# A change to a kernel

A Trainium2 kernel in raw Bass. Each change is traced through the code before it is run; then its result is given, and at the end why.

## The inputs

From the reference program:

~~~python
kernel_name = 'mk_recurrent_d2_jaxref_r8_ea4c8f'
~~~

The reference program's inputs, by name, type and shape:

~~~text
L0_attn_x: float32 [16, 256, 128]
L0_attn_w_qkv: float32 [384, 128]
L0_attn_b_qkv: float32 [384]
L0_attn_w_o: float32 [128, 128]
L0_attn_b_o: float32 [128]
L0_ffn_centroids: float32 [8, 128]
L0_ffn_ln_g: float32 [128]
L0_ffn_ln_b: float32 [128]
L0_ffn_w1: float32 [8, 128, 512]
L0_ffn_b1: float32 [8, 512]
L0_ffn_w2: float32 [8, 512, 128]
L0_ffn_b2: float32 [8, 128]
L1_attn_Wq: float32 [8, 8]
L1_attn_Wk: float32 [8, 8]
L1_attn_Wv: float32 [8, 8]
L1_ffn_Wg: float32 [128, 8]
L1_ffn_W1: float32 [8, 128, 256]
L1_ffn_b1: float32 [8, 256]
L1_ffn_W2: float32 [8, 256, 128]
L1_ffn_b2: float32 [8, 128]
~~~

## The kernel

This version passes the check below. Parts that the changes do not touch are left out, as marked.

~~~python
from contextlib import ExitStack
import numpy as np
import concourse.bass as bass
from concourse import mybir
F32, BF16, F16 = mybir.dt.float32, mybir.dt.bfloat16, mybir.dt.float16
I32, U32, U16 = mybir.dt.int32, mybir.dt.uint32, mybir.dt.uint16
ALU, ACT, AX = mybir.AluOpType, mybir.ActivationFunctionType, mybir.AxisListType
P = 128
B, S, D = 16, 256, 128
H, HD = 16, 8
TOK = B * S
NT = TOK // P
GT = 4
GN = GT * P
NG = NT // GT
E0, F0 = 8, 512
CAP = TOK // E0
E1, H1 = 8, 256
EPS = 1e-5
REP = 16
ROUNDS = 4
# ... lines 22 to 31 stand in the diff
    j = (p % REP).astype(np.float64)
    cols = [j * STEPS[0] * HALF] + [(j * STEPS[r] - DONE[r]) * HALF for r in range(1, ROUNDS)]
    cols += [j * STEPS[0]] + [j * STEPS[r] - DONE[r] for r in range(1, ROUNDS)]
    first = (p % REP == 0)[:, None]
    earlier = first & (p[:, None] // REP < p[None, :] // REP)
    low = np.tril(np.ones((E1, E1)), -1)[None].repeat(P, 0)
    return {
        "c_ident": np.eye(P, dtype=np.float32),
# ... lines 40 to 47 left out
class Chain:
    def __init__(self, engine, sem):
        self.engine, self.sem, self.base, self.n = engine, sem, 0, 0
    def link(self, ins):
        ins.then_inc(self.sem, 1)
        self.n += 1
        self.engine.wait_ge(self.sem, self.base + self.n)
# ... lines 55 to 59 left out
def flat(ap):
    return ap.rearrange("p a n -> p (a n)")
def two_layers(nc, a, out):
    with ExitStack() as ctx:
        def sb(name, shape, dt=F32):
            return ctx.enter_context(nc.sbuf_tensor(name, shape, dt))
# ... lines 66 to 81 stand in the diff
        v_all = sb("v_all", [P, NT, D])
        arena = sb("arena", [P, 12288])
        STACKS_END = STACK * 2 * H * S // 2
# ... lines 85 to 92 stand in the diff
        xT, zT = pool_tile[:, 0:2, :], pool_tile[:, 2:4, :]
        qkf = pool_tile[:, 4:8, :].rearrange("p (a w) n -> p a w n", a=2)
        probs = pool_tile
        parts = parts_sb[:, :].rearrange("p (a i w n) -> p a i w n", a=2, i=3, w=2)
        sT = s_all[0:E0, :, :].rearrange("p t d -> p (t d)")
        v_b = sb("v_b", [P, 2, 2, H, 32])
        o_b = sb("o_b", [P, 2, 4, S])
# ... lines 100 to 107 left out
        cnt = sb("cnt", [P, 3], F16)
        junk16 = sb("junk16", [P, REP])
        st = sb("st", [P, 6])
        T, L, BASE, DIG, QUOTA = (st[:, i:i + 1] for i in range(5))
        eidT = sb("eidT", [P, NT])
        hot = sb("hot", [P, E0, NT], F16)
        key_f, key_h = khi[:, 0:S], khi[:, S:2 * S].bitcast(U16).rearrange("p (w f) -> p w f", w=2)
        tot, posa = khi[:, 0:E0 * NT], khi[:, E0 * NT:2 * E0 * NT]
# ... lines 116 to 122 stand in the diff
        def carve(start, *shape):
            n = int(np.prod(shape))
            names = "abcd"[:len(shape)]
            dims = {c: k for c, k in zip(names, shape)}
            return arena[:, start:start + n].rearrange(f"p ({' '.join(names)}) -> p {' '.join(names)}", **dims)
        w1e, w2e = carve(0, 2, F0), carve(1024, 2, 4, D)
        zl, nT = carve(2048, 2, GT, D), carve(3072, 2, GN)
        hT, ho = carve(4096, 2, 4, GN), carve(8192, 2, GT, D)
        b1e, b2e = carve(9216, 2, 4), carve(9224, 2, D)
        xT_all, w1m, w2m = carve(0, NG, GN), carve(4096, E1, H1), carve(6144, E1, 2, D)
        hm, vsum = carve(8192, 2, 2, GN), carve(10240, B, D)
# ... lines 134 to 140 stand in the diff
        ds = late[:, 0:NT * H].rearrange("p (t h) -> p t h", t=NT)
        gl = late[:, 512:512 + NT * E1].rearrange("p (t e) -> p t e", t=NT)
        scm = late[:, 768:768 + 2 * GT * E1].rearrange("p (a t e) -> p a t e", a=2, t=GT)
        scT = late[0:E1, 1024:1024 + 2 * GN].rearrange("p (a n) -> p a n", a=2)
        small = sb("small", [P, NT])
        hmax = sb("hmax", [P, 2 * H])
        pairs = pool_tile[:, 0:4, :].rearrange("p a n -> p (a n)").rearrange("p (t e f) -> p t e f", t=NT, e=E1)
        pairs2 = pool_tile[:, 4:8, :].rearrange("p a n -> p (a n)").rearrange("p (t e f) -> p t e f", t=NT, e=E1)
        x1T = pool_tile[:, 0:2, :]
        acc, gate = xst, zst
# ... lines 151 to 161 stand in the diff
        v_ready, lt_ready, lt_free = sem("v_ready"), sem("lt_ready"), sem("lt_free")
        pv_done, pv_free = sem("pv_done"), sem("pv_free")
        cnt_ready, cnt_sum, fin_ready, fin_sum = sem("cnt_ready"), sem("cnt_sum"), sem("fin_ready"), sem("fin_sum")
        ot_done, vals_ready, vt_done, vt_evac = sem("ot_done"), sem("vals_ready"), sem("vt_done"), sem("vt_evac")
        s_done, s_evac = sem("s_done"), sem("s_evac")
        eid_ready, eid_tr, hot_ready, pos_mm = sem("eid_ready"), sem("eid_tr"), sem("hot_ready"), sem("pos_mm")
        z_ready, pos_ready, scattered, gathered = sem("z_ready"), sem("pos_ready"), sem("scattered"), sem("gathered")
        e_in = [sem("e_in0"), sem("e_in1")]
# ... lines 170 to 177 stand in the diff
            sem("lg_ready"), sem("exp_done"), sem("vrhs_ready"), sem("vs_mm"), sem("vs_evac"))
        sct_in, sct_done, sct_evac, b2_done = sem("sct_in"), sem("sct_done"), sem("sct_evac"), sem("b2_done")
        hm_done, hm_evac, ym_done, ym_free = sem("hm_done"), sem("hm_evac"), sem("ym_done"), sem("ym_free")
        acc_ready, gate_done, out_ready, stored = sem("acc_ready"), sem("gate_done"), sem("out_ready"), sem("stored")
        x_t = a["x"].rearrange("(n p) d -> p n d", p=P)
        out_t = out.rearrange("(n p) d -> p n d", p=P)
# ... lines 184 to 203 stand in the diff
        SEARCH_LINKS = 35
        def hold(engine, semaphore, value):
            if not isinstance(value, int):
                value = engine.to_reg(value)
                engine.wait_ge(w_in, W_ALL)
            engine.wait_ge(semaphore, value)
        block = ctx.enter_context(nc.Block())
        @block.sync
# ... lines 212 to 232 stand in the diff
            sp.dma_start(d_score, sT).then_inc(score_out, 16)
            sp.wait_ge(score_out, 16)
            sp.dma_start(key_f, d_score.rearrange("e (c f) -> (e c) f", f=S)).then_inc(score_in, 16)
            for n in range(1, 4):
                hold(sp, stack_in, HALF_LOAD * n)
                load_half(n // 2, n // 2, n % 2)
# ... lines 239 to 241 left out
            for g in range(NG):
                for w in range(2):
                    src = d_keys[w].rearrange("(e g c) f -> g e (c f)", e=E0, g=NG)[g:g + 1, 0:E0 - 1, :]
                    sp.dma_start(keys[g * REP:(g + 1) * REP, w, :, :],
                                 src.broadcast_to([REP, E0 - 1, GN])).then_inc(keys_in, 16)
            def put_max(b, slot):
                hold(sp, nm_evac, b + 1)
                for part in range(2):
                    sp.dma_start(stacks[MROW + part:MROW + part + 1, slot, 0, :, :].rearrange(
                        "p h (c q) -> p (h c) q", c=2), nmT[32 * part:32 * part + 32, :]).then_inc(nm_in, 16)
# ... lines 252 to 265 left out
            def load_expert(e, par):
                sp.dma_start(w1e[:, par], flat(a["w1"][:, bass.ds(e, 1), :])).then_inc(e_in[par], 16)
                sp.dma_start(w2e[:, par].rearrange("p t n -> p (t n)"),
                             flat(a["w2"][:, bass.ds(e, 1), :])).then_inc(e_in[par], 16)
                sp.dma_start(b1e[:, par], flat(a["b1"][:, bass.ds(e, 1), :])).then_inc(e_in[par], 16)
                sp.dma_start(b2e[:, par], a["b2"][bass.ds(e, 1), :].broadcast_to([P, D])).then_inc(e_in[par], 16)
                sp.dma_start(zl[:, par], sorted_t[:, bass.ds(e * GT, GT), :]).then_inc(e_in[par], 16)
            sp.wait_ge(lt_ready, H * B)
            sp.wait_ge(scattered, 16 * NT)
            load_expert(0, 0)
            load_expert(1, 1)
            sp.sem_inc(ffn_out, 32)
            def next_expert(e, par, more):
                hold(sp, y_evac, e + 3)
                hold(sp, ffn_out, (e + 2) * 16)
                sp.dma_start(ffn_t[:, bass.ds(e * GT, GT), :], ho[:, par]).then_inc(ffn_out, 16)
# ... lines 282 to 288 left out
            sp.wait_ge(y_evac, E0 + 2)
            sp.wait_ge(ffn_out, 16 * (E0 + 2))
            sp.dma_start(w1m.rearrange("p e n -> p (e n)"), a["w1m"]).then_inc(m_in, 16)
            sp.dma_start(w2m.rearrange("p e t n -> p (e t n)"), a["w2m"]).then_inc(m_in, 16)
            sp.sem_inc(stored, 32)
            with sp.Fori(0, ROUNDS_A) as i:
                for par in range(2):
                    g = i * 2 + par
                    hold(sp, out_ready, g + 1)
                    hold(sp, stored, (g + 2) * 16)
                    sp.dma_start(out_t[:, bass.ds(g * GT, GT), :], outs[:, par]).then_inc(stored, 16)
            sp.wait_ge(stored, 16 * (NG + 2))
# ... lines 301 to 327 stand in the diff
                    "p k (h d) -> p k h d", h=H)).then_inc(v_ready, 1)
            gp.wait_ge(zeroed, 1)
            gp.wait_ge(v_evac, NG + 1)
            with gp.Fori(0, B // 2) as i:
                for par in range(2):
                    copy_v(i * 2 + par, par)
            gp.wait_ge(z_ready, 1)
            gp.wait_ge(pos_ready, 1)
            for t in range(NT):
                gp.indirect_dma_start(d_sorted, bass.IndirectOffsetOnAxis(ap=pos[:, t:t + 1], axis=0),
                                      routed[:, t, :], None).then_inc(scattered, 16)
            gp.wait_ge(ffn_out, 16 * (E0 + 2))
            for t in range(NT):
# ... lines 341 to 348 stand in the diff
                    hold(gp, x1_evac, g + 1)
# ... lines 350 to 370 stand in the diff
                act.wait_ge(pv_done, m + 9)
                if quad == 0:
                    act.wait_ge(ot_done, m // 4 + 1)
                nc.scalar.activation(o_b[:, par, quad, :], bank[PV][:, 0:S], ACT.Copy).then_inc(pv_free, 1)
            def turn_vals(b):
# ... lines 376 to 379 left out
            def batch(b, par, before):
                for quad in range(4):
                    act.wait_ge(pv_done, b * 4 + quad + 7)
                    for h in range(quad * 4, quad * 4 + 4):
                        act.wait_ge(lt_ready, b * H + h + 1)
                        nc.scalar.activation(probs[:, h % 8, :], bank[LT[h % 2]][:, :], ACT.Exp,
                                             scale=float(HD) ** -0.5).then_inc(lt_free, 1)
# ... lines 387 to 399 left out
            act.sem_inc(h_evac, 2)
            def turn_z(e, par):
                act.wait_ge(zt_done, e + 1)
                nc.scalar.activation(nT[:, par], bank[0][:, :], ACT.Identity, bias=ln_gb[:, 1:2],
                                     scale=ln_gb[:, 0:1]).then_inc(nt_ready, 1)
            def expert(e, par, more):
                for ft in range(4):
                    act.wait_ge(h_done, e * 4 + ft + 1)
                    nc.scalar.activation(hT[:, par, ft, :], bank[1 + ft % 2][:, :], ACT.Gelu_apprx_tanh,
                                         bias=b1e[:, par, ft:ft + 1]).then_inc(h_evac, 1)
# ... lines 410 to 412 left out
            with act.Fori(0, E0 // 2 - 1) as i:
                for par in range(2):
                    expert(i * 2 + par, par, True)
            expert(E0 - 2, 0, True)
            expert(E0 - 1, 1, False)
            with act.Fori(0, NG) as g:
# ... lines 419 to 424 stand in the diff
                    act.wait_ge(tr1_done, g + 3)
                    act.wait_ge(x1_copied, g + 1)
                    for c in range(2):
                        ins = nc.scalar.activation(x1T[:, par, c * S:(c + 1) * S], bank[0][:, c * S:(c + 1) * S],
                                                   ACT.Copy, accum_out=xsum[:, bass.ds(g * 2 + c, 1)])
# ... lines 430 to 433 left out
            nc.scalar.activation(ds, ds, ACT.Exp, scale=float(D) ** -0.5).then_inc(exp_done, 1)
            for r in range(B // 4):
                act.wait_ge(vs_mm, 4 * (r + 1))
                nc.scalar.activation(vsum[:, r * 4:(r + 1) * 4, :].rearrange("p c n -> p (c n)"),
                                     bank[3 + r % 2][:, :], ACT.Copy).then_inc(vs_evac, 1)
            act.sem_inc(hm_evac, 2)
            act.sem_inc(gate_done, 2)
            with act.Fori(0, ROUNDS_A) as i:
                for par in range(2):
                    g = i * 2 + par
                    act.wait_ge(sct_done, g + 1)
                    nc.scalar.activation(scT[:, par, :], bank[6][0:E1, :], ACT.Copy).then_inc(sct_evac, 1)
                    for e in range(E1):
                        act.wait_ge(hm_done, (g * E1 + e) + 1)
                        act.wait_ge(ym_done, (g * E1 + e) + 1)
                        for t in range(2):
                            ins = nc.scalar.activation(hm[:, e % 2, t, :], bank[2 * (e % 2) + t][:, :], ACT.Relu,
                                                       bias=b1m[:, e, t:t + 1])
                        ins.then_inc(hm_evac, 1)
                    act.wait_ge(acc_ready, g + 1)
                    nc.scalar.activation(gate[:, par], acc[:, par], ACT.Silu).then_inc(gate_done, 1)
        @block.tensor
        def _(pe):
# ... lines 457 to 480 stand in the diff
            pe.wait_ge(v_evac, NG + 1)
            def max_unit(b, slot, u):
                if u % 8 == 0:
                    pe.wait_ge(stack_in, (2 * b + u // 8 + 1) * HALF_LOAD)
                pe.wait_ge(mx_free, b * 16 + u + 1)
# ... lines 486 to 491 left out
            def logits(b, slot, h):
                pe.wait_ge(lt_free, b * H + h + 1)
# ... lines 494 to 531 left out
            def turn_max(b):
                pe.wait_ge(nm_ready, b + 1)
                turn(bank[CNT][:, :].bitcast(BF16)[:, P:2 * P], nm[:, :], ident_b[:, :]).then_inc(nm_tr, 1)
            def batch(b, par, before, ahead, half=None, e=None):
                pe.wait_ge(nm_in, (b + 1) * 32)
                for h in range(H):
# ... lines 538 to 556 left out
                    if half == 1 and h == 14:
                        pe.wait_ge(fin_ready, e + 1)
                        mm(bank[CNT][:, 0:1], nge[:, :], cnt[:, 1:2], start=True, stop=False)
                        mm(bank[CNT][:, 0:1], neq[:, :], cnt[:, 2:3], start=False, stop=True).then_inc(fin_sum, 1)
# ... lines 561 to 576 left out
            mm(bank[1][:, 0:E0 * NT], ones_h[:, 0:P], hot_f, start=True, stop=True).then_inc(pos_mm, 1)
# ... lines 578 to 610 left out
            mm(bank[6][:, P:2 * P], wqkv8[:, 2, :], wqkv8[:, 3, :], start=True, stop=True).then_inc(w8_done, 1)
            pe.sem_inc(tr1_done, 2)
            pe.wait_ge(w8_evac, 2)
# ... lines 614 to 639 left out
            pe.wait_ge(m_in, 32)
            pe.sem_inc(ym_done, 2)
            with pe.Fori(0, ROUNDS_A) as i:
                for par in range(2):
# ... lines 644 to 648 left out
                    def hidden(e):
                        pe.wait_ge(hm_evac, g * E1 + e + 1)
# ... lines 651 to 660 left out
                    for e in range(E1):
                        if e + 1 < E1:
                            hidden(e + 1)
                        pe.wait_ge(hm_evac, g * E1 + e + 3)
                        pe.wait_ge(ym_free, g * E1 + e + 1)
# ... lines 666 to 671 left out
        def _(dve):
# ... lines 673 to 679 left out
            dve.sem_inc(v_evac, 1)
            dve.sem_inc(split_done, 2)
            def statistics():
                s6 = [stat6[:, :, k] for k in range(6)]
                ch.link(v.tensor_tensor(mean[:, :], s6[1], s6[4], ALU.add))
                ch.link(v.tensor_scalar(mean[:, :], mean[:, :], 0.5, None, ALU.mult))
                ch.link(v.tensor_tensor(rstd2[:, :], s6[1], s6[4], ALU.subtract))
                ch.link(v.tensor_tensor(rstd2[:, :], rstd2[:, :], rstd2[:, :], ALU.mult))
# ... lines 688 to 729 stand in the diff
                dve.wait_ge(mx_ready, b * 16 + u + 1)
                hp, qt = u // 2, u % 2
                return v.tensor_reduce(mx[:, 2 * hp:2 * hp + 2, qt],
                                       bank[MX[u % 2]][:, :].rearrange("p (h k) -> p h k", h=2),
                                       AX.X, ALU.max).then_inc(mx_free, 1)
            def split_max(b):
# ... lines 736 to 738 left out
                v.scalar_tensor_tensor(lo, mx_f, -1.0, hi, ALU.mult,
                                       ALU.subtract).then_inc(nm_ready, 1)
# ... lines 741 to 744 left out
            def values(b):
                dve.wait_ge(ot_done, b + 3)
                for qt in range(2):
                    o = bank[TR[qt]][:, :].rearrange("p (h n) -> p h n", n=32)
                    ins = v.reciprocal(rec[:, qt, :], o[:, :, HD])
                ch.link(ins)
                for qt in range(2):
                    o = bank[TR[qt]][:, :].rearrange("p (h n) -> p h n", n=32)
                    ins = v.tensor_tensor(vals[:, qt, :].rearrange("p (h n) -> p h n", n=HD), o[:, :, 0:HD],
                                          rec[:, qt, :].unsqueeze(2).broadcast_to([P, H, HD]), ALU.mult)
                ins.then_inc(vals_ready, 1)
# ... lines 756 to 774 left out
            def try_thresholds(half):
                src = (khi, key2)[half]
# ... lines 777 to 802 left out
            def make_keys():
                dve.wait_ge(score_in, 16)
# ... lines 805 to 835 left out
            dve.wait_ge(keys_in, 16 * 2 * NG)
# ... lines 837 to 841 left out
            v.sem_inc(eid_ready, 1)
# ... lines 843 to 851 left out
            v.tensor_tensor(routed[:, :, :], xn_all[:, :, :], rstd2[:, :].unsqueeze(2).broadcast_to([P, NT, D]),
                            ALU.mult).then_inc(z_ready, 1)
# ... lines 854 to 863 left out
            dve.sem_inc(y_evac, 2)
            def expert(e, par):
                dve.wait_ge(y_done, e + 1)
                dve.wait_ge(ffn_out, (e + 1) * 16)
                v.tensor_tensor(ho[:, par], bank[3 + par][:, :].rearrange("p (t n) -> p t n", t=GT),
                                b2e[:, par].unsqueeze(1).broadcast_to([P, GT, D]), ALU.add).then_inc(y_evac, 1)
# ... lines 870 to 872 left out
            dve.wait_ge(w8_done, 1)
            v.tensor_tensor(bd_a[:, :], bank[6][:, 0:P], block_mask[:, :], ALU.mult).then_inc(w8_evac, 1)
            v.tensor_tensor(bd_v[:, :], bank[6][:, P:2 * P], block_mask[:, :], ALU.mult).then_inc(w8_evac, 1)
            dve.wait_ge(gathered, 16 * NT)
            with dve.Fori(0, NG) as g:
                at = bass.ds(g * GT, GT)
                v.tensor_tensor(routed[:, at, :], routed[:, at, :], xn_all[:, at, :], ALU.add).then_inc(gin_ready, 1)
            with dve.Fori(0, NG) as g:
                at = bass.ds(g * GT, GT)
                ch.loop(g, 2)
                dve.wait_ge(silu_done, g + 1)
                ch.link(v.tensor_tensor(s_all[:, at, :], s_all[:, at, :], routed[:, at, :], ALU.mult))
                ch.link(v.tensor_tensor(x_all[:, at, :], x_all[:, at, :], s_all[:, at, :], ALU.add))
                for t in range(GT):
                    one = bass.ds(g * GT + t, 1)
                    ins = v.bn_stats(flat(stat6[:, one, :]), flat(x_all[:, one, :]))
# ... lines 889 to 896 stand in the diff
                for par in range(2):
                    g = i * 2 + par
                    at = bass.ds(g * GT, GT)
                    dve.wait_ge(tr1_done, g + 1)
                    for t in range(GT):
                        one = bass.ds(g * GT + t, 1)
                        ins = v.tensor_scalar(xst[:, par, t, :], flat(x_all[:, one, :]), mean[:, one], rstd[:, one],
# ... lines 904 to 913 left out
            dve.wait_ge(x1_copied, NG + 2)
# ... lines 915 to 924 left out
            v.tensor_tensor(gl, gl, small[:, :].unsqueeze(2).broadcast_to([P, NT, E1]),
                            ALU.subtract).then_inc(lg_ready, 1)
# ... lines 927 to 931 left out
            v.tensor_tensor(ds4, ds4, wide, ALU.subtract).then_inc(lg_ready, 1)
# ... lines 933 to 942 left out
            for c in range(B):
                if c >= 2:
                    dve.wait_ge(vs_mm, c - 1)
                else:
                    dve.wait_ge(x1_evac, NG)
                v.tensor_scalar(vrhs[:, c % 2, :], bd_v[:, :], xsum[:, c:c + 1], None, ALU.mult).then_inc(vrhs_ready, 1)
            dve.sem_inc(ym_free, 2)
            with dve.Fori(0, ROUNDS_A) as i:
                ch.loop(i, 6)
                for par in range(2):
                    g = i * 2 + par
                    at = bass.ds(g * GT, GT)
                    v.tensor_copy(scm[:, par], gl[:, at, :]).then_inc(sct_in, 1)
# ... lines 956 to 958 left out
                    for e in range(E1):
                        dve.wait_ge(ym_done, g * E1 + e + 3)
# ... lines 961 to 964 left out
                        dve.wait_ge(ym_free, g * E1 + e + 3)
                    v.sem_inc(acc_ready, 1)
                    dve.wait_ge(vs_evac, B // 4)
                    dve.wait_ge(stored, (g + 1) * 16)
                    for c in range(2):
                        pr = ds[:, bass.ds((g * 2 + c) * 2, 2), :].unsqueeze(3).broadcast_to([P, 2, H, HD])
                        vs = vsum[:, bass.ds(g * 2 + c, 1), :].broadcast_to([P, 2, D]).rearrange(
                            "p f (h n) -> p f h n", n=HD)
                        ins = v.tensor_tensor(outs[:, par, 2 * c:2 * c + 2, :].rearrange("p f (h n) -> p f h n", n=HD),
                                              pr, vs, ALU.mult)
                    ch.link(ins)
                    dve.wait_ge(gate_done, g + 3)
# ... lines 977 to 985 stand in the diff
    a = {k: np.asarray(t) for k, t in inputs.items()}
    w = a["L0_attn_w_qkv"].reshape(H, 3, HD, D)
    bias = a["L0_attn_b_qkv"].reshape(H, 3, HD)
    rep = lambda m: np.tile(m, (1, H))
    lay = {
# ... lines 991 to 999 stand in the diff
        "b2": a["L0_ffn_b2"],
        "w8": np.concatenate([rep(a["L1_attn_Wq"]), rep(a["L1_attn_Wk"]), rep(a["L1_attn_Wv"]),
                              rep(np.eye(HD, dtype=np.float32))], 1),
        "w_g": a["L1_ffn_Wg"],
        "w1m": a["L1_ffn_W1"].transpose(1, 0, 2).reshape(D, E1 * H1),
        "b1m": a["L1_ffn_b1"].reshape(E1, 2, P).transpose(2, 0, 1).reshape(P, 2 * E1),
        "w2m": a["L1_ffn_W2"].reshape(E1, 2, P, D).transpose(2, 0, 1, 3).reshape(P, E1 * 2 * D),
# ... lines 1007 to 1012 stand in the diff
        t = np.ascontiguousarray(lay[name])
        arrays[f"in_{name}"] = t
        aps[name] = nc.dram_tensor(f"in_{name}", t.shape, mybir.dt.from_np(t.dtype), kind="ExternalInput").ap()
    out = nc.dram_tensor("out_0", (TOK, D), F32, kind="ExternalOutput").ap()
    two_layers(nc, aps, out)
    got = run_bass_kernel_spmd(nc, [arrays], core_ids=[0])
    return got.results[0]["out_0"].reshape(B, S, D)
~~~

## The check

Each version is built for the chip and then run in the instruction-level simulator with its race detector on. The run must end, and the outputs must be finite and agree with the reference within bounds. A version can fail by a data race, a semaphore race, a deadlock, NaN or inf, wrong values, a read of memory that it has not written, or a refusal by the build. The simulator fills memory that was never written with NaN and refuses most reads of bytes that still belong to an earlier tile. The race detector takes semaphore waits and drains, with what follows from them, as order. Queue order serves between TensorE's matmuls and transposes, except in the row-tile case below; on another engine it does not order a compute instruction's write after an earlier compute instruction's read, whatever the distance. It also counts as data races, when nothing orders them, two engines on one PSUM bank and 32-partition quadrant, reads included; two matmuls from different row tiles of one tiling mode into one bank and quadrant; and two Pool instructions in which different Q7 cores both read or both write the same 16 partitions, the cores being counted from each operand's start partition. A wait on an engine's compute instruction covers its earlier compute instructions. Most reads of SBUF or PSUM bytes last written under another tensor's name are refused, padding included.

## Change 1, to the kernel above

~~~diff
--- before.py
+++ after.py
@@ -22,10 +22,12 @@
 HALF = 65536.0
 STEPS = [float(REP ** (ROUNDS - 1 - r)) for r in range(ROUNDS)]
 DONE = [sum(STEPS[:r]) for r in range(ROUNDS + 1)]
-SLOTS_Q = (0, 0, 0, 1, 1, 2)
-SLOTS_K = (0, 1, 2, 0, 1, 0)
+RUNS = ((0, 3), (3, 2), (5, 1))
 KROWS = 96
 MROW = 96
+PACK = {"c_ident": P, "c_block": P, "c_thr": 2 * ROUNDS, "c_low": E1 * E1, "w_q": P, "w_k": P, "w_v": P, "w_o": P,
+        "cent": E0, "b_qk": 2, "ln_gb": 2, "w_g": E1, "b1m": 2 * E1}
+PACK_H = {"c_pick": REP, "c_nge": P, "c_neq": P, "c_tri": P}
 STACK = 2
 def host_constants():
     p = np.arange(P)
@@ -66,16 +68,18 @@
         def sem(name):
             return ctx.enter_context(nc.semaphore(name))
         bank = [ctx.enter_context(nc.psum_tensor(f"bank{i}", [P, 512], F32)) for i in range(8)]
-        ident, block_mask = sb("ident", [P, P]), sb("block_mask", [P, P])
+        pack, pack_h = sb("pack", [P, sum(PACK.values())]), sb("pack_h", [P, sum(PACK_H.values())], F16)
+        def packed(tile, widths, name):
+            start = sum(list(widths.values())[:list(widths).index(name)])
+            return tile[:, start:start + widths[name]]
+        ident, block_mask, thr, low_f, w_q, w_k, w_v, w_o, cent, b_qk, ln_gb, w_g, b1m_f = (
+            packed(pack, PACK, n) for n in PACK)
+        pick, nge, neq, tri = (packed(pack_h, PACK_H, n) for n in PACK_H)
+        low = low_f.rearrange("p (a b) -> p a b", a=E1)
+        b1m = b1m_f.rearrange("p (e t) -> p e t", e=E1)
         ident_b, ident_h = sb("ident_b", [P, P], BF16), sb("ident_h", [P, P], F16)
-        thr = sb("thr", [P, 2 * ROUNDS])
-        pick, nge = sb("pick", [P, REP], F16), sb("nge", [P, P], F16)
-        neq, tri = sb("neq", [P, P], F16), sb("tri", [P, P], F16)
-        low = sb("low", [P, E1, E1])
         ones_h, ones_f = sb("ones_h", [P, GN], F16), sb("ones_f", [P, P])
-        w_q, w_k, w_v, w_o = (sb(n, [P, P]) for n in ("w_q", "w_k", "w_v", "w_o"))
-        b_qk, b_v, b_o = sb("b_qk", [P, 2]), sb("b_v", [P, P]), sb("b_o", [P, P])
-        cent, ln_gb = sb("cent", [P, E0]), sb("ln_gb", [P, 2])
+        b_v, b_o = sb("b_v", [P, P]), sb("b_o", [P, P])
         x_all = sb("x_all", [P, NT, D])
         xn_all = sb("xn_all", [P, NT, D])
         s_all = sb("s_all", [P, NT, D])
@@ -85,8 +89,9 @@
         stacks = arena[:, 0:STACKS_END].bitcast(BF16).rearrange("p (s w h t) -> p s w h t", s=STACK, w=2, h=H)
         keys = sb("keys", [P, 2, E0 - 1, GN], U16)
         stat6, mean, var = sb("stat6", [P, NT, 6]), sb("mean", [P, NT]), sb("var", [P, NT])
-        tmp_s, rstd, rstd2, zscale = (sb(n, [P, NT]) for n in ("tmp_s", "rstd", "rstd2", "zscale"))
-        half_neg = sb("half_neg", [P, NT])
+        rstd2 = sb("rstd2", [P, NT])
+        squares, roots_all, scales = (sb(n, [P, 2 * NT]) for n in ("squares", "roots_all", "scales"))
+        roots, rstd, zscale = roots_all[:, :], scales[:, 0:NT], scales[:, NT:2 * NT]
         xst, zst = sb("xst", [P, 2, GT, D]), sb("zst", [P, 2, GT, D])
         parts_sb = sb("parts_sb", [P, 2 * 3 * 2 * 512], BF16)
         pool_tile = sb("pool_tile", [P, 8, 512])
@@ -116,7 +121,7 @@
         pos_f, pos = sb("pos_f", [P, NT]), sb("pos", [P, NT], I32)
         def dram(name, shape, dt=F32):
             return nc.dram_tensor(name, shape, dt).ap()
-        d_parts = dram("d_parts", [3, 2, P, TOK], BF16)
+        d_parts = dram("d_parts", [2, 3 * HD, H, TOK], BF16)
         d_score = dram("d_score", [E0, TOK])
         d_keys = dram("d_keys", [2, E0 * REP, S], U16)
         d_sorted, d_ffn = dram("d_sorted", [TOK, D]), dram("d_ffn", [TOK, D])
@@ -134,7 +139,7 @@
         routed = v_all
         wqkv8 = sb("wqkv8", [8, 4, D])
         bd_a, bd_v = sb("bd_a", [P, P]), sb("bd_v", [P, P])
-        w_g, b1m, b2m = sb("w_g", [P, E1]), sb("b1m", [P, E1, 2]), sb("b2m", [E1, D])
+        b2m = sb("b2m", [E1, D])
         xsum = sb("xsum", [P, B])
         vrhs = sb("vrhs", [P, 2, D])
         late = o_b[:, :, :, :].rearrange("p a b n -> p (a b n)")
@@ -151,11 +156,12 @@
         outs = pool_tile[:, 4:8, :].rearrange("p a (t d) -> p a t d", t=GT)
         x_in = [sem(f"x_in{g}") for g in range(NG)]
         w_in, chain_s, pool_s = sem("w_in"), sem("dve_chain"), sem("pool_chain")
-        idents, zeroed, var_ok, rstd_ok = sem("idents"), sem("zeroed"), sem("var_ok"), sem("rstd_ok")
+        idents, zeroed, var_ok, root_ok = sem("idents"), sem("zeroed"), sem("var_ok"), sem("root_ok")
         st_ready, xn_copied, tr_done, t_evac = sem("st_ready"), sem("xn_copied"), sem("tr_done"), sem("t_evac")
         proj_done, qk_evac, v_evac, sc_evac = sem("proj_done"), sem("qk_evac"), sem("v_evac"), sem("sc_evac")
-        part1, rest1, part2, split_done = sem("part1"), sem("rest1"), sem("part2"), sem("split_done")
-        parts_out, score_out, score_in = sem("parts_out"), sem("score_out"), sem("score_in")
+        rest1, part2, split_done = sem("rest1"), sem("part2"), sem("split_done")
+        parts_out = [sem("parts_out0"), sem("parts_out1")]
+        score_out, score_in = sem("score_out"), sem("score_in")
         key_ready, key_out, keys_in = sem("key_ready"), sem("key_out"), sem("keys_in")
         stack_in, mx_ready, mx_free = sem("stack_in"), sem("mx_ready"), sem("mx_free")
         nm_ready, nm_tr, nm_evac, nm_in = sem("nm_ready"), sem("nm_tr"), sem("nm_evac"), sem("nm_in")
@@ -170,8 +176,8 @@
         zt_done, nt_ready, h_done, h_evac = sem("zt_done"), sem("nt_ready"), sem("h_done"), sem("h_evac")
         y_done, y_evac, ffn_out = sem("y_done"), sem("y_evac"), sem("ffn_out")
         gin_ready, silu_done = sem("gin_ready"), sem("silu_done")
-        m_in, var1_ok, rstd1_ok, w8_done, w8_evac = (
-            sem("m_in"), sem("var1_ok"), sem("rstd1_ok"), sem("w8_done"), sem("w8_evac"))
+        m_in, var1_ok, root1_ok, w8_done, w8_evac = (
+            sem("m_in"), sem("var1_ok"), sem("root1_ok"), sem("w8_done"), sem("w8_evac"))
         st1_ready, tr1_done, x1_evac, x1_copied = sem("st1_ready"), sem("tr1_done"), sem("x1_evac"), sem("x1_copied")
         yg_done, yg_evac = sem("yg_done"), sem("yg_evac")
         lg_ready, exp_done, vrhs_ready, vs_mm, vs_evac = (
@@ -184,20 +190,16 @@
         sorted_t = d_sorted.rearrange("(n p) d -> p n d", p=P)
         ffn_t = d_ffn.rearrange("(n p) d -> p n d", p=P)
         first_loads = [
-            (ident[:, :], a["c_ident"]), (block_mask[:, :], a["c_block"]), (thr[:, :], a["c_thr"]),
-            (pick[:, :], a["c_pick"]), (nge[:, :], a["c_nge"]), (neq[:, :], a["c_neq"]), (tri[:, :], a["c_tri"]),
-            (low[:, :, :].rearrange("p a b -> p (a b)"), a["c_low"]),
-            (w_q[:, :], a["w_q"]), (w_k[:, :], a["w_k"]), (w_v[:, :], a["w_v"]), (w_o[:, :], a["w_o"]),
-            (cent[:, :], a["cent"]), (b_qk[:, 0:1], a["b_q"]), (b_qk[:, 1:2], a["b_k"]),
-            (ln_gb[:, 0:1], a["ln_g"]), (ln_gb[:, 1:2], a["ln_b"]),
-            (b_v[:, :], a["b_v"].broadcast_to([P, P])), (b_o[:, :], a["b_o"].broadcast_to([P, P])),
-            (w_g[:, :], a["w_g"]), (b1m[:, :, :].rearrange("p e t -> p (e t)"), a["b1m"]), (b2m[:, :], a["b2m"]),
+            (pack[:, :], a["pack"]), (b_v[:, :], a["b_v"].broadcast_to([P, P])), (pack_h[:, :], a["pack_h"]),
+            (b_o[:, :], a["b_o"].broadcast_to([P, P])), (b2m[:, :], a["b2m"]),
             (wqkv8[:, :, :].rearrange("p a n -> p (a n)"), a["w8"]),
         ]
         W_ALL = 16 * len(first_loads)
-        HALF_LOAD = 16 * (len(SLOTS_Q) + len(SLOTS_K))
+        HALF_LOAD = 16 * 2 * len(RUNS)
+        PARTS_STORE = 16 * 3 * 2
         ROUNDS_A = NG // 2
         PAIRS = (B - 2) // 2
+        TX, TZ = (0, 6), (1, 7)
         LT, MX, PV, CNT, TR = (2, 3), (0, 1), 4, 5, (6, 7)
         UNITS = [range(-(-h * 16 // 12), min(16, -(-(h + 1) * 16 // 12))) for h in range(H)]
         E_LOADS = 16 * 5
@@ -212,21 +214,24 @@
         def _(sp):
             for g in range(NG):
                 sp.dma_start(x_all[:, g * GT:(g + 1) * GT, :], x_t[:, g * GT:(g + 1) * GT, :]).then_inc(x_in[g], 16)
-            sp.sem_inc(parts_out, 32)
             with sp.Fori(0, ROUNDS_A) as i:
                 for par in range(2):
-                    g = i * 2 + par
-                    hold(sp, split_done, g + 3)
-                    hold(sp, parts_out, (g + 2) * 16)
-                    sp.dma_start(d_parts[:, :, :, bass.ds(g * GN, GN)].rearrange("i w p n -> p (i w) n"),
-                                 parts[:, par].rearrange("p i w n -> p (i w) n")).then_inc(parts_out, 16)
-            sp.wait_ge(parts_out, 16 * (NG + 2))
+                    hold(sp, split_done, i * 2 + par + 3)
+                    for part in range(3):
+                        for w in range(2):
+                            block_row = (part, 2 - part)[w] * HD
+                            sp.dma_start(d_parts[w, block_row:block_row + HD, :, bass.ds((i * 2 + par) * GN, GN)]
+                                         .rearrange("d h t -> h d t"),
+                                         parts[:, par, part, w, :]).then_inc(parts_out[par], 16)
+            for par in range(2):
+                sp.wait_ge(parts_out[par], PARTS_STORE * ROUNDS_A)
             def load_half(b, slot, half):
                 hs = slice(half * H // 2, (half + 1) * H // 2)
-                for w, slots in ((0, SLOTS_Q), (1, SLOTS_K)):
-                    for s, part in enumerate(slots):
-                        src = d_parts[part, w].rearrange("(h d) t -> d h t", d=HD)[:, hs, bass.ds(b * S, S)]
-                        sp.dma_start(stacks[s * HD:(s + 1) * HD, slot, w, hs, :], src).then_inc(stack_in, 16)
+                for w in range(2):
+                    for start, n in RUNS:
+                        first = (0, 3 - n)[w] * HD
+                        sp.dma_start(stacks[start * HD:(start + n) * HD, slot, w, hs, :],
+                                     d_parts[w, first:first + n * HD, hs, bass.ds(b * S, S)]).then_inc(stack_in, 16)
             sp.wait_ge(zeroed, 1)
             load_half(0, 0, 0)
             sp.wait_ge(sc_evac, NG + 1)
@@ -301,27 +306,16 @@
         @block.gpsimd
         def _(gp):
             pc = Chain(gp, pool_s)
-            for dst, src in first_loads:
-                gp.dma_start(dst, src).then_inc(w_in, 16)
             gp.sem_inc(xn_copied, 2)
-            pc.link(gp.memset(half_neg[:, :], -0.5))
+            pc.link(gp.memset(arena[:, 0:STACKS_END], 0.0))
+            gp.memset(stacks[MROW:MROW + 2, :, 1, :, :], 1.0).then_inc(zeroed, 1)
             pc.link(gp.memset(v_b[:, :, :, :, :], 0.0))
             pc.link(gp.memset(v_b[:, :, :, :, HD:HD + 1], 1.0))
-            for n, to in ((1, rstd), (2, rstd2)):
-                hold(gp, var_ok, n)
-                gp.tensor_tensor(to[:, :], tmp_s[:, :], half_neg[:, :], ALU.pow).then_inc(rstd_ok, 1)
             with gp.Fori(0, ROUNDS_A) as i:
                 for par in range(2):
                     g = i * 2 + par
                     hold(gp, st_ready, g + 1)
                     gp.tensor_copy(xn_all[:, bass.ds(g * GT, GT), :], xst[:, par]).then_inc(xn_copied, 1)
-                    hold(gp, qk_evac, g + 1)
-                    hold(gp, parts_out, (g + 1) * 16)
-                    gp.tensor_copy(parts[:, par, 0], qkf[:, par]).then_inc(part1, 1)
-                    hold(gp, rest1, g + 1)
-                    gp.tensor_copy(parts[:, par, 1], qkf[:, par]).then_inc(part2, 1)
-            pc.link(gp.memset(arena[:, 0:STACKS_END], 0.0))
-            gp.memset(stacks[MROW:MROW + 2, :, 1, :, :], 1.0).then_inc(zeroed, 1)
             def copy_v(b, par):
                 hold(gp, pv_done, b * 4 + 4)
                 gp.tensor_copy(v_b[:, par, :, :, 0:HD], v_all[:, bass.ds(b * 2, 2), :].rearrange(
@@ -341,8 +335,6 @@
                 gp.indirect_dma_start(routed[:, t, :], None, d_ffn,
                                       bass.IndirectOffsetOnAxis(ap=pos[:, t:t + 1], axis=0)).then_inc(gathered, 16)
             gp.sem_inc(x1_copied, 2)
-            gp.wait_ge(var1_ok, 1)
-            gp.tensor_tensor(rstd[:, :], tmp_s[:, :], half_neg[:, :], ALU.pow).then_inc(rstd1_ok, 1)
             with gp.Fori(0, ROUNDS_A) as i:
                 for par in range(2):
                     g = i * 2 + par
@@ -350,21 +342,42 @@
                     gp.tensor_copy(flat(xT_all[:, bass.ds(g, 1), :]), x1T[:, par]).then_inc(x1_copied, 1)
         @block.scalar
         def _(act):
+            for dst, src in first_loads:
+                nc.scalar.dma_start(dst, src).then_inc(w_in, 16)
+            act.wait_ge(var_ok, 1)
+            nc.scalar.activation(roots, roots, ACT.Sqrt).then_inc(root_ok, 1)
             act.wait_ge(w_in, W_ALL)
             act.sem_inc(sc_evac, 1)
-            with act.Fori(0, ROUNDS_A) as i:
-                for par in range(2):
-                    g = i * 2 + par
-                    act.wait_ge(tr_done, g + 3)
-                    nc.scalar.activation(xT[:, par], bank[0][:, :], ACT.Copy)
-                    nc.scalar.activation(zT[:, par], bank[1][:, :], ACT.Identity, bias=ln_gb[:, 1:2],
-                                         scale=ln_gb[:, 0:1]).then_inc(t_evac, 1)
-                    act.wait_ge(proj_done, g + 1)
-                    act.wait_ge(split_done, g + 1)
-                    nc.scalar.activation(qkf[:, par, 0], bank[2][:, :], ACT.Identity, bias=b_qk[:, 0:1])
-                    nc.scalar.activation(qkf[:, par, 1], bank[3][:, :], ACT.Identity,
-                                         bias=b_qk[:, 1:2]).then_inc(qk_evac, 1)
-                    nc.scalar.activation(sT[:, bass.ds(g * GN, GN)], bank[5][0:E0, :], ACT.Copy).then_inc(sc_evac, 1)
+            def turned(g, par):
+                act.wait_ge(tr_done, g + 1)
+                nc.scalar.activation(xT[:, par], bank[TX[par]][:, :], ACT.Copy)
+                nc.scalar.activation(zT[:, par], bank[TZ[par]][:, :], ACT.Identity, bias=ln_gb[:, 1:2],
+                                     scale=ln_gb[:, 0:1]).then_inc(t_evac, 1)
+            def projected(g, par, more, stored_before):
+                act.wait_ge(proj_done, g + 1)
+                act.wait_ge(split_done, g + 1)
+                if stored_before is not None:
+                    act.wait_ge(parts_out[par], stored_before)
+                for w in range(2):
+                    nc.scalar.activation(qkf[:, par, w], bank[2 + w][:, :], ACT.Identity, bias=b_qk[:, w:w + 1])
+                for w in range(2):
+                    ins = nc.scalar.activation(parts[:, par, 0, w], bank[2 + w][:, :], ACT.Identity,
+                                               bias=b_qk[:, w:w + 1])
+                ins.then_inc(qk_evac, 1)
+                nc.scalar.activation(sT[:, bass.ds(g * GN, GN)], bank[5][0:E0, :], ACT.Copy).then_inc(sc_evac, 1)
+                if more:
+                    turned(g + 2, par)
+                act.wait_ge(rest1, g + 1)
+                nc.scalar.activation(parts[:, par, 1], qkf[:, par], ACT.Copy).then_inc(part2, 1)
+            for par in range(2):
+                turned(par, par)
+            for par in range(2):
+                projected(par, par, True, None)
+            with act.Fori(1, ROUNDS_A - 1) as i:
+                for par in range(2):
+                    projected(i * 2 + par, par, True, i * PARTS_STORE)
+            for par in range(2):
+                projected(NG - 2 + par, par, False, (ROUNDS_A - 1) * PARTS_STORE)
             act.sem_inc(lt_free, 2)
             act.sem_inc(pv_free, 1)
             def keep_o(m, par, quad):
@@ -419,6 +432,8 @@
                 act.wait_ge(gin_ready, g + 1)
                 v = routed[:, bass.ds(g * GT, GT), :]
                 nc.scalar.activation(v, v, ACT.Silu).then_inc(silu_done, 1)
+            act.wait_ge(var1_ok, 1)
+            nc.scalar.activation(roots[:, 0:NT], roots[:, 0:NT], ACT.Sqrt).then_inc(root1_ok, 1)
             with act.Fori(0, ROUNDS_A) as i:
                 for par in range(2):
                     g = i * 2 + par
@@ -457,24 +472,32 @@
             mm, turn = nc.tensor.matmul, nc.tensor.transpose
             pe.wait_ge(w_in, W_ALL)
             pe.wait_ge(idents, 1)
-            pe.sem_inc(tr_done, 2)
-            with pe.Fori(0, ROUNDS_A) as i:
-                for par in range(2):
-                    g = i * 2 + par
-                    pe.wait_ge(st_ready, g + 1)
-                    for n, src in ((0, xst), (1, zst)):
-                        for t in range(GT):
-                            ins = turn(bank[n][:, t * P:(t + 1) * P], src[:, par, t, :], ident[:, :])
-                    ins.then_inc(tr_done, 1)
-                    pe.wait_ge(t_evac, g + 1)
-                    pe.wait_ge(sc_evac, g + 1)
-                    mm(bank[2][:, :], w_q[:, :], xT[:, par], start=True, stop=True)
-                    mm(bank[3][:, :], w_k[:, :], xT[:, par], start=True, stop=True)
-                    pe.wait_ge(v_evac, g + 1)
+            def turn_rows_a(g, par):
+                pe.wait_ge(st_ready, g + 1)
+                for n, src in ((TX[par], xst), (TZ[par], zst)):
                     for t in range(GT):
-                        mm(bank[4][:, t * P:(t + 1) * P], xT[:, par, t * P:(t + 1) * P], w_v[:, :],
-                           start=True, stop=True)
-                    mm(bank[5][0:E0, :], cent[:, :], zT[:, par], start=True, stop=True).then_inc(proj_done, 1)
+                        ins = turn(bank[n][:, t * P:(t + 1) * P], src[:, par, t, :], ident[:, :])
+                ins.then_inc(tr_done, 1)
+            def projections(g, par):
+                pe.wait_ge(t_evac, g + 1)
+                pe.wait_ge(sc_evac, g + 1)
+                mm(bank[2][:, :], w_q[:, :], xT[:, par], start=True, stop=True)
+                mm(bank[3][:, :], w_k[:, :], xT[:, par], start=True, stop=True)
+                pe.wait_ge(v_evac, g + 1)
+                for t in range(GT):
+                    mm(bank[4][:, t * P:(t + 1) * P], xT[:, par, t * P:(t + 1) * P], w_v[:, :],
+                       start=True, stop=True)
+                mm(bank[5][0:E0, :], cent[:, :], zT[:, par], start=True, stop=True).then_inc(proj_done, 1)
+            turn_rows_a(0, 0)
+            turn_rows_a(1, 1)
+            projections(0, 0)
+            with pe.Fori(0, ROUNDS_A - 1) as i:
+                for par in range(2):
+                    g = i * 2 + par + 1
+                    pe.wait_ge(t_evac, g)
+                    turn_rows_a(g + 1, par)
+                    projections(g, 1 - par)
+            projections(NG - 1, 1)
             pe.sem_inc(ot_done, 2)
             pe.sem_inc(pv_done, 8)
             pe.wait_ge(sc_evac, NG + 1)
@@ -688,42 +711,57 @@
                 ch.link(v.tensor_tensor(var[:, :], s6[2], s6[5], ALU.add))
                 ch.link(v.scalar_tensor_tensor(var[:, :], rstd2[:, :], D / 4.0, var[:, :], ALU.mult, ALU.add))
                 ch.link(v.tensor_scalar(var[:, :], var[:, :], 1.0 / D, None, ALU.mult))
+            def both_scales(ready, rooted, n=2):
+                sq, rt, sc = squares[:, 0:n * NT], roots_all[:, 0:n * NT], scales[:, 0:n * NT]
+                ch.link(v.tensor_scalar(sq[:, 0:NT], var[:, :], EPS, None, ALU.add))
+                if n == 2:
+                    ch.link(v.tensor_scalar(sq[:, NT:], var[:, :], 1 + EPS, EPS * EPS, ALU.mult, ALU.add))
+                v.tensor_copy(rt, sq).then_inc(ready, 1)
+                dve.wait_ge(rooted, 1)
+                ch.link(v.reciprocal(sc, rt))
+                ch.link(v.tensor_tensor(rt, sc, sc, ALU.mult))
+                ch.link(v.tensor_tensor(rt, rt, sq, ALU.mult))
+                ch.link(v.tensor_scalar(rt, rt, -0.5, 1.5, ALU.mult, ALU.add))
+                ch.link(v.tensor_tensor(sc, sc, rt, ALU.mult))
             for g in range(NG):
                 dve.wait_ge(x_in[g], 16)
                 for t in range(g * GT, (g + 1) * GT):
                     ins = v.bn_stats(stat6[:, t, :], x_all[:, t, :])
             ch.link(ins)
             statistics()
-            v.tensor_scalar(tmp_s[:, :], var[:, :], EPS, None, ALU.add).then_inc(var_ok, 1)
-            dve.wait_ge(rstd_ok, 1)
-            ch.link(v.tensor_tensor(var[:, :], var[:, :], rstd[:, :], ALU.mult))
-            ch.link(v.tensor_tensor(var[:, :], var[:, :], rstd[:, :], ALU.mult))
-            v.tensor_scalar(tmp_s[:, :], var[:, :], EPS, None, ALU.add).then_inc(var_ok, 1)
-            dve.wait_ge(rstd_ok, 2)
-            ch.link(v.tensor_tensor(zscale[:, :], rstd2[:, :], rstd[:, :], ALU.mult))
+            both_scales(var_ok, root_ok)
+            ch.link(v.tensor_tensor(rstd2[:, :], zscale, rstd, ALU.mult))
+            ch.link(v.tensor_tensor(rstd2[:, :], rstd2[:, :], squares[:, 0:NT], ALU.mult))
             dve.wait_ge(w_in, W_ALL)
             v.tensor_copy(ident_b[:, :], ident[:, :])
             v.tensor_copy(ident_h[:, :], ident[:, :]).then_inc(idents, 1)
-            with dve.Fori(0, ROUNDS_A) as i:
-                for par in range(2):
-                    g = i * 2 + par
-                    dve.wait_ge(tr_done, g + 1)
-                    dve.wait_ge(xn_copied, g + 1)
-                    for dst, by in ((xst, rstd), (zst, zscale)):
-                        for t in range(GT):
-                            at = bass.ds(g * GT + t, 1)
-                            ins = v.tensor_scalar(dst[:, par, t, :], flat(x_all[:, at, :]), mean[:, at], by[:, at],
-                                                  ALU.subtract, ALU.mult)
-                    ins.then_inc(st_ready, 1)
-                    dve.wait_ge(proj_done, g + 1)
-                    v.tensor_tensor(v_all[:, bass.ds(g * GT, GT), :],
-                                    bank[4][:, :].rearrange("p (t n) -> p t n", t=GT),
-                                    b_v[:, :].unsqueeze(1).broadcast_to([P, GT, P]), ALU.add).then_inc(v_evac, 1)
-                    dve.wait_ge(part1, g + 1)
-                    v.tensor_tensor(qkf[:, par], qkf[:, par], parts[:, par, 0], ALU.subtract).then_inc(rest1, 1)
-                    dve.wait_ge(part2, g + 1)
-                    v.tensor_tensor(parts[:, par, 2], qkf[:, par], parts[:, par, 1],
-                                    ALU.subtract).then_inc(split_done, 1)
+            def normalise(g, par):
+                for dst, by in ((xst, rstd), (zst, zscale)):
+                    for t in range(GT):
+                        at = bass.ds(g * GT + t, 1)
+                        ins = v.tensor_scalar(dst[:, par, t, :], flat(x_all[:, at, :]), mean[:, at], by[:, at],
+                                              ALU.subtract, ALU.mult)
+                ins.then_inc(st_ready, 1)
+            def keep_v_and_split(g, par, more):
+                dve.wait_ge(proj_done, g + 1)
+                v.tensor_tensor(v_all[:, bass.ds(g * GT, GT), :],
+                                bank[4][:, :].rearrange("p (t n) -> p t n", t=GT),
+                                b_v[:, :].unsqueeze(1).broadcast_to([P, GT, P]), ALU.add).then_inc(v_evac, 1)
+                if more:
+                    dve.wait_ge(xn_copied, g + 3)
+                    normalise(g + 2, par)
+                dve.wait_ge(qk_evac, g + 1)
+                v.tensor_tensor(qkf[:, par], qkf[:, par], parts[:, par, 0], ALU.subtract).then_inc(rest1, 1)
+                dve.wait_ge(part2, g + 1)
+                v.tensor_tensor(parts[:, par, 2], qkf[:, par], parts[:, par, 1],
+                                ALU.subtract).then_inc(split_done, 1)
+            for par in range(2):
+                normalise(par, par)
+            with dve.Fori(0, ROUNDS_A - 1) as i:
+                for par in range(2):
+                    keep_v_and_split(i * 2 + par, par, True)
+            for par in range(2):
+                keep_v_and_split(NG - 2 + par, par, False)
             dve.sem_inc(mx_free, 2)
             dve.sem_inc(s_evac, 1)
             def row_max(b, u):
@@ -889,8 +927,7 @@
             ch.end(NG)
             ch.link(v.memset(small[:, :], 0.0))
             statistics()
-            v.tensor_scalar(tmp_s[:, :], var[:, :], EPS, None, ALU.add).then_inc(var1_ok, 1)
-            dve.wait_ge(rstd1_ok, 1)
+            both_scales(var1_ok, root1_ok, 1)
             dve.sem_inc(yg_evac, 1)
             with dve.Fori(0, ROUNDS_A) as i:
                 ch.loop(i, 2)
@@ -977,9 +1014,7 @@
                     ch.link(v.tensor_tensor(outs[:, par], outs[:, par], gate[:, par], ALU.mult))
                     v.tensor_tensor(outs[:, par], outs[:, par], x_all[:, at, :], ALU.add).then_inc(out_ready, 1)
             ch.end(ROUNDS_A)
-_INS = ["x", "w_q", "w_k", "w_v", "w_o", "b_q", "b_k", "b_v", "b_o", "cent", "ln_g", "ln_b", "w1", "b1", "w2", "b2",
-        "w8", "w_g", "w1m", "b1m", "w2m", "b2m",
-        "c_ident", "c_block", "c_thr", "c_pick", "c_nge", "c_neq", "c_tri", "c_low"]
+_INS = ["x", "pack", "pack_h", "b_v", "b_o", "w1", "b1", "w2", "b2", "w8", "w1m", "w2m", "b2m"]
 def kernel(**inputs):
     import concourse.bacc as bacc
     from concourse.bass_utils import run_bass_kernel_spmd
@@ -991,9 +1026,9 @@
         "x": a["L0_attn_x"].reshape(TOK, D),
         "w_q": w[:, 0].reshape(D, D).T, "w_k": w[:, 1].reshape(D, D).T, "w_v": w[:, 2].reshape(D, D).T,
         "w_o": a["L0_attn_w_o"].T,
-        "b_q": bias[:, 0].reshape(D, 1), "b_k": bias[:, 1].reshape(D, 1), "b_v": bias[:, 2].reshape(1, D),
+        "b_qk": bias[:, 0:2].transpose(0, 2, 1).reshape(D, 2), "b_v": bias[:, 2].reshape(1, D),
         "b_o": a["L0_attn_b_o"].reshape(1, D),
-        "cent": a["L0_ffn_centroids"].T, "ln_g": a["L0_ffn_ln_g"].reshape(D, 1), "ln_b": a["L0_ffn_ln_b"].reshape(D, 1),
+        "cent": a["L0_ffn_centroids"].T, "ln_gb": np.stack([a["L0_ffn_ln_g"], a["L0_ffn_ln_b"]], 1),
         "w1": a["L0_ffn_w1"].transpose(1, 0, 2),
         "b1": a["L0_ffn_b1"].reshape(E0, 4, P).transpose(2, 0, 1),
         "w2": a["L0_ffn_w2"].reshape(E0, 4, P, D).transpose(2, 0, 1, 3).reshape(P, E0, 4 * D),
@@ -1007,6 +1042,8 @@
         "b2m": a["L1_ffn_b2"],
         **host_constants(),
     }
+    lay["pack"] = np.concatenate([lay[n] for n in PACK], 1)
+    lay["pack_h"] = np.concatenate([lay[n] for n in PACK_H], 1)
     nc = bacc.Bacc("TRN2", target_bir_lowering=False, num_devices=1)
     arrays, aps = {}, {}
     for name in _INS:
~~~

### Trace

1. Hunks in order.
- `RUNS`, `PACK` and `PACK_H` replace `SLOTS_Q/K`.
- Constants and weights become slices of `pack` and `pack_h`.
- `squares`, `roots_all` and `scales` are new; `rstd` and `zscale` are halves of `scales`.
- `d_parts` becomes [2, 24, H, TOK].
- `parts_out` is split per parity, `part1` is removed, and `root_ok` and `root1_ok` are new.
- Six first loads: `W_ALL`=96, `HALF_LOAD`=96, `PARTS_STORE`=96, `TX`=(0,6), `TZ`=(1,7).
- SP stores six blocks per group, and `load_half` loads by runs.
- Pool loses the loads, the `pow` ops and the part copies; the arena memset moves up.
- ScalarE issues the loads, runs `Sqrt`, and writes `parts[:, par, 0]` and `parts[:, par, 1]`.
- PE and DVE phase A run two groups ahead, and `both_scales` is added.
- Host: `b_qk`, `ln_gb` and the packs.

2. Host `b_qk`. `bias` has shape [H, 3, HD], and `w_q` columns are indexed `h*8+d`, so partition `p=h*8+d`. `bias[:, 0:2]` is [H, 2, HD], `.transpose(0, 2, 1)` gives [H, HD, 2], and `.reshape(D, 2)` gives row `h*8+d`, column w. This matches the old `b_q` and `b_k`. `ln_gb` stacks to [128, 2]. `cent` is [128, 8], and `b1m` is [128, 16], as `PACK` sizes it. The width sum is 128·6+8+64+8+2+2+8+16=876. The line that builds `c_low` is left out; the old load viewed the destination as [P, 64], which fits `E1*E1`.

3. Stack layout. For w=0 the blocks are stored as p0,p1,p2 and `first`=0, so the runs give rows p0,p1,p2 | p0,p1 | p0. For w=1 the blocks are stored as p2,p1,p0 and `first=(3-n)*8`, giving p2,p1,p0 | p1,p0 | p0. The pairs are (0,2),(1,1),(2,0),(0,1),(1,0),(0,0), the same set as the old `zip(SLOTS_Q, SLOTS_K)`. Both cover rows 0–47.
The store has a DRAM side `h d t` [16,8,512] against 128 partitions × 512, so partition `h*8+d` lands at (d,h) with contiguous 1 KiB rows. The element order and counts agree, but the ranks of the two patterns differ. The Trainium skill does not say whether the builder accepts that, so it stays a build risk. The load is [n·8, 8, 256] on both sides.

4. Scales. `rstd`=(var+eps)^-½ with one Newton step, `sc·(1.5−0.5·sc²·sq)`. The old `zscale` was rstd·(var·rstd²+eps)^-½ = (var+eps(var+eps))^-½ = (var(1+eps)+eps²)^-½, which is the new second half. The new `rstd2` is zscale·rstd·(var+eps) = zscale/rstd, as before.
Ordering: `tensor_copy(rt, sq)` follows linked writes, and `Sqrt` waits on `var_ok`. `reciprocal` waits on `rooted`, and every later op is linked. In layer 1 the n=1 call rewrites `rstd` long after its phase A readers, with linked instructions in between.
The lines of `ch.loop` and `ch.end` are left out. Links outside a loop only advance `n`. ScalarE reaches the second `Sqrt` after its Silu loop, which DVE has already consumed through `silu_done`, so no cycle forms.

5. DMA semaphores. Each parity semaphore gains 96 per group. `act.wait_ge(parts_out[par], i*96)` sits in `projected(2i+par)`. The next batch on that semaphore is for that same group; it waits on `split_done ≥ g+3`, which follows `part2`, which follows this wait. The counts cannot mix, and the final value is 4·96=384. `hold(sp, stack_in, HALF_LOAD*n)` now counts six DMAs, which is 96.

6. PE order with ROUNDS_A=4: T0, T1, P0; then g=1: T2(par0), P1(1); g=2: T3(1), P2(0); and so on to g=6: T7(1), P6(0); then P7. The parities are correct.
T(g+1) overwrites the banks of T(g−1). `t_evac ≥ g` means `turned(g−1)` has finished, which frees them.
`turned(g+2)` writes `xT[par]` and `zT[par]` after `proj_done ≥ g+1`, so P(g) has already read them.
P(g) rewrites banks 2, 3 and 5 after `sc_evac ≥ g+1` (preset 1). That means `projected(g−1)`'s score copy is done, and it also covers the four earlier bank reads. Bank 4 is guarded by `v_evac`.

7. Is there a cycle? T2 needs `st_ready ≥ 3`, from `normalise(2)` in `keep(0)`. That needs `proj_done ≥ 1` (P0 precedes T2) and `xn_copied ≥ 3` (preset 2, plus copy 0). T3 needs `normalise(3)` in `keep(1)`.
`keep(1)` needs `keep(0)` to finish, which needs `part2 ≥ 1`. ScalarE reaches that after `turned(2)` (`tr_done ≥ 3`, from T2) and `rest1 ≥ 1`. Both arrive, and P1 precedes T3.
P2 needs `t_evac ≥ 3` and `sc_evac ≥ 3` from `projected(1)`, whose waits (`proj_done 2`, `split_done 2` preset) are met before its `turned(3)` wait. In the last trips `more` is false for g=6 and g=7. Nothing circular appears.

8. SBUF hazards.
- `normalise(g+2)` overwrites `xst` and `zst`: `proj_done ≥ g+1` covers T(g), and `xn_copied ≥ g+3` covers Pool's copy g.
- `qkf[par]` is rewritten after `split_done ≥ g+1`, i.e. group g−2 finished. That instruction followed `part2`, so ScalarE's own earlier read of `qkf` is covered.
- `parts[par,1]` is written after the `parts_out` wait. DVE's write of `parts[par,2]` follows `part2`, which follows that same wait.
- The bf16 value of part 0 is now rounded from PSUM plus bias, and `rest1` subtracts the stored value, so the split stays consistent.
- The last DVE op reads `qkf` written by its own `rest1` op, and that order comes through `part2`.

9. Removed preset. `pe.sem_inc(tr_done, 2)` is gone, and both its users are rewritten: DVE no longer waits on it, and ScalarE uses g+1. `tr1_done` is a separate semaphore.

10. Pool. The arena memset is linked before the ones row is written, and `zeroed` gates SP's loads. The arena has no printed phase A user. `hold` with a register value still waits on `w_in`. The `v_b` memsets are linked before `copy_v`.
The first `normalise` calls follow `ident_h`'s copy with no shared bytes. Later uses of banks 6 and 7 come after PE's `sc_evac ≥ NG+1`, which follows `turned(7)`.

11. New operands. `act.Fori(1, …)` with the register wait `i * PARTS_STORE` has the same form as other register waits. `bank[0]` and `bank[1]` later serve as MX, ordered behind the same `sc_evac` wait. `dve.wait_ge(w_in, W_ALL)` precedes the read of `ident`. The matmul operands are column slices of `pack` that start at partition 0. The `pack_h` offsets 16, 144 and 272 are element aligned. SBUF growth is under 1 KiB per partition.

12. Weighing. No certain fault was found. The riskiest new access is ScalarE's write of `parts[:, par, 0]` while an earlier store could still be reading it, and `act.wait_ge(parts_out[par], stored_before)` closes it. What remains is the store with mismatched ranks in step 3 and unprinted lines. The forecast is a pass.

Verdict before the run: it passes the check (chance of passing: 66 in 100).

### Result

The version failed with a data race.

~~~text
RaceCondition: Serialization hazard (Pool instruction with Q7 core 0 writing SBUF partitions 96-111 then Pool instruction with Q7 core 6 writing SBUF partitions 96-111): the earlier instruction is Pool instruction #6 and engine Pool is only synchronized with Pool instructions through #5 when the current instruction issues; two Q7 cores both reading, or both writing, the same 16 SBUF partitions at the same time can corrupt data and hang the Pool engine (seen on trn2 hardware). Make the Pool engine wait for the earlier instruction's completion before it issues the current one.
Earlier instruction:
I-518 :  PL Memset wait:S[pool_chain]>=1 out=[dt.bfloat16@arena_set+2363392:[[24576, 2], [8192, 2], [1, 4096]]] mode=Const constant=16256  update:S[zeroed]++1
Current instruction:
I-519 :  PL Memset out=[dt.float32@v_b_set:[[2048, 128], [1, 2048]]] mode=Const constant=0  update:S[pool_chain]++1
~~~

## Trying a fix

The earlier instruction, I-518, is `gp.memset(stacks[MROW:MROW + 2, :, 1, :, :], 1.0)`. Its operand starts at partition 96, so counting from there gives core 0 partitions 96-111. The current one, I-519, clears `v_b` from partition 0, so core 6 has those partitions. I-518 increments only `zeroed`; the last `pc.link` wait covers the arena memset, hence the synchronization only through #5. Formerly the `v_b` memsets came first and `gp.wait_ge(zeroed, 1)` stood between the ones memset and `copy_v`. Moving the stack memsets above the `v_b` ones set this off, since that wait now comes too late. A repair can make Pool wait for I-518 before I-519. A wait on `zeroed` directly behind it keeps the early clearing. The other printed Pool compute operands start at partition 0.

~~~diff
--- before.py
+++ after.py
@@ -310,4 +310,5 @@
             pc.link(gp.memset(arena[:, 0:STACKS_END], 0.0))
             gp.memset(stacks[MROW:MROW + 2, :, 1, :, :], 1.0).then_inc(zeroed, 1)
+            gp.wait_ge(zeroed, 1)
             pc.link(gp.memset(v_b[:, :, :, :, :], 0.0))
             pc.link(gp.memset(v_b[:, :, :, :, HD:HD + 1], 1.0))
~~~

`zeroed` reaches 1 only when the ones memset completes, so core 6 cannot start the `v_b` write before core 0 has finished. The memset depends only on the linked arena memset, so the wait forms no cycle and changes no count. The later wait on `zeroed` is then already met. The remaining risk is a second fault behind this early stop, in the reordered phase A, the split stores or the left-out lines; the printed waits there trace cleanly. Chance of passing: 82 in 100.

The patched version passed the check.

The run confirms that Pool's wait on `zeroed` removes the hazard and that no second fault stood behind it in the simulator; the patched version was not run on a chip. The patch cures the fault: the `v_b` clearing now starts only after the ones-row memset has completed. It gives up only the overlap of those two memsets, and all of the change stays. No other printed place needs the same mend.

## Why change 1 failed

Deciding rule, from the check's text: two Pool instructions in which different Q7 cores both read or both write the same 16 partitions need a wait or an explicit drain between them, the cores being counted from each operand's start partition. It holds even where the two tensors share no bytes. `link` waits after its own instruction, so it puts nothing in front of the first `v_b` memset.

Before the change, the links of the `v_b` memsets ordered them before the ones-row memset.

The message says that such a pair can corrupt data and hang the Pool engine, as seen on trn2 hardware.

The trace in hindsight. Step 10 visited the lines and missed the pair: "The arena memset is linked before the ones row is written" and "The `v_b` memsets are linked before `copy_v`." Both statements are true, but the step never asked what sits between the ones-row memset and the first `v_b` memset, and it did not compare the start partitions of the two writes.

The printed code showed the fault. `MROW = 96` gives a start partition unlike that of `v_b`. The memset carries `.then_inc(zeroed, 1)` without `pc.link`, and in the failing version Pool's wait on `zeroed` comes after the `xn_all` loop.

Step 12 therefore named the wrong riskiest access. The build risk raised in step 3, the store with differing ranks, was not a fault: the patched version keeps that store and passed. The counts 876, 96 and 384 recount correctly.

To carry over. When a Pool compute instruction is moved, compare the start partitions of its operands with those of the Pool compute instructions before and after it. Where different Q7 cores would both read or both write the same 16 partitions, find the Pool wait on the earlier instruction's completion, or an explicit drain between the two. A write starting at partition 96 followed by a write over all 128 partitions needs that wait or drain, even when the tensors differ.
